# A change to a kernel

A Trainium2 kernel in raw Bass. Each change is traced through the code before it is run; then its result is given, and at the end why.

## The inputs

From the reference program:

~~~python
kernel_name = 'mk_prb_d2_jaxref_r8_1374e3'
~~~

The reference program's inputs, by name, type and shape:

~~~text
L0_attn_x: float32 [32, 256, 128]
L0_attn_W_qkv: float32 [128, 384]
L0_attn_W_out: float32 [128, 128]
L0_ffn_router_w: float32 [64, 128]
L0_ffn_e_bias: float32 [64]
L0_ffn_Wg: float32 [64, 128, 64]
L0_ffn_Wu: float32 [64, 128, 64]
L0_ffn_Wd: float32 [64, 64, 128]
L0_ffn_SWg: float32 [128, 128]
L0_ffn_SWu: float32 [128, 128]
L0_ffn_SWd: float32 [128, 128]
L1_attn_Wq: float32 [128, 128]
L1_attn_bq: float32 [128]
L1_attn_Wk: float32 [128, 128]
L1_attn_bk: float32 [128]
L1_attn_Wv: float32 [128, 128]
L1_attn_bv: float32 [128]
L1_attn_Wm1: float32 [256, 128]
L1_attn_bm1: float32 [128]
L1_attn_Wm2: float32 [128, 128]
L1_attn_bm2: float32 [128]
L1_attn_Wo: float32 [256, 128]
L1_attn_bo: float32 [128]
L1_ffn_gate_w: float32 [8, 128]
L1_ffn_w1: float32 [8, 256, 128]
L1_ffn_w2: float32 [8, 128, 256]
L1_ffn_w3: float32 [8, 256, 128]
~~~

## The kernel

This version passes the check below. Parts that the changes do not touch are left out, as marked.

~~~python
from contextlib import ExitStack
import concourse.bass as bass
import numpy as np
from concourse import mybir
FP32 = mybir.dt.float32
FP32R = mybir.dt.float32r
INT32 = mybir.dt.int32
ALU = mybir.AluOpType
ACT = mybir.ActivationFunctionType
AX = mybir.AxisListType.X
P = 128
SEQ = 256
TOKENS = 32 * SEQ
CHUNK = 512
ROWS = CHUNK // P
SEQS = CHUNK // SEQ
CHUNKS = TOKENS // CHUNK
HEADS, HEAD = 16, 8
ROPE_BASE = 500000.0
EXPERTS0, FF0, GROUPS0, TOP_GROUPS0, TOP0, SCALE0 = 64, 64, 8, 4, 8, 2.5
EXPERTS1, FF1, TOP1 = 8, 256, 2
WINDOW, TOP_KEYS = 4, 8
PAIRS0 = EXPERTS0 * FF0 // P
TILES0 = PAIRS0 + 1
HALVES1 = FF1 // P
PARTS1 = EXPERTS1 * HALVES1
FAR = -1.0e30
CHOSEN = -5.0e29
EPS_LN, EPS_DEN, EPS_W = 1e-5, 1e-6, 1e-20
KEYS = [(0, P), (P, SEQ)]
KEYCOLS = P + SEQ
STAGES_W = 10
DOWN_PART = 8
RING = 4
LAG0, LAG1 = 4, 3
TILES_UNDER_XS, TILES_UNDER_XST, TILES_UNDER_WEIGHTS = 8, 12, 22
HBUFS = 5
HI_BUFS, LO_BUFS, SPLIT_LATE = 1, 1, 3
COEF_TILES = 4
COEF_RING = 3
COEF_LOADS = PAIRS0 // COEF_TILES
TILES = CHUNKS * TILES0
SPARSE = CHUNKS - 1
SPARE1 = EXPERTS1 - 1
BLOCKS1 = TOP1 * SPARSE + SPARE1
REGION = SPARSE * CHUNK
SLOTS = EXPERTS1 * REGION + SPARE1 * CHUNK
SPARSE_UNITS = BLOCKS1 * HALVES1
UNITS1 = SPARSE_UNITS + PARTS1
STEPS = TILES + UNITS1 + 8
ROW1 = P + 2
COMBINE = UNITS1 - 3
COMBINED = STEPS - TILES - COMBINE
KEY0 = 1 << 17
BUFS1 = 5
XPLACES = 8
XBUFS = 3
YRING = 7
ATTENTION0 = [(1, "keys0"), (2, "k_rope"), (4, "q"), (5, "q_copy"), (6, "k_min"), (8, "q_cos"), (9, "q_sin"), (10, "q_min"),
              (12, "feat_exp"), (13, "q_feat"), (14, "k_feat"), (16, "kvsum"), (17, "kvmask"), (19, "num0"), (20, "num1"), (20, "mix0"),
              (24, "mix1"), (26, "mixT")]
FINISH0 = [(4, "yT"), (5, "y_add")]
ROUTE0 = [(0, "stats0"), (2, "norm0"), (4, "xT0"), (5, "x_lo0"), (8, "vr0"), (8, "vr1"), (9, "score"),
          (18, "choice"), (18, "pair4"), (19, "pair2"), (20, "pair1"), (21, "gtop"), (22, "gstrike"), (23, "groups"), (24, "top8"),
          (25, "strike"), (26, "weigh"), (28, "coefT")]
ROUTE0_SECOND = [(at + 2 if at < 10 else at + 1 if at < 14 else at, what) for at, what in ROUTE0]
ROUTE1 = [(5, "stats1"), (7, "norm1"), (8, "xT1"), (9, "x_lo1"), (10, "vl0"), (10, "vl1"), (11, "top1"), (12, "gate_exp"), (23, "softmax"), (30, "select"),
          (31, "prefix"), (39, "rank"), (40, "key"), (41, "first2"), (42, "slot"), (43, "send0"), (45, "send1"), (47, "send2"), (48, "send3"),
          (49, "send4"), (51, "send5"), (53, "send6"), (54, "send7")]
ROUTE1_THEN = [(at, what) for at, what in ROUTE1 if not what.startswith("send")] + [(43 + n, f"send{n}") for n in range(TOP1 * ROWS)]
ROUTE1_LAST = [(5, "stats1"), (7, "norm1"), (8, "xT1"), (9, "x_lo1"), (10, "vl0"), (10, "vl1"), (11, "top1"), (12, "gate_exp"), (14, "softmax"), (15, "select"),
               (16, "prefix"), (17, "rank"), (18, "key"), (19, "first2"), (20, "slot"), (20, "table"), (21, "send0"), (21, "send1"), (22, "send2"), (22, "send3"),
               (23, "send4"), (23, "send5"), (24, "send6"), (24, "send7")]
ROUTE1_DENSE = [(5, "stats1"), (7, "norm1"), (8, "xT1"), (9, "x_lo1"), (10, "vl0"), (10, "vl1"), (11, "top1"), (12, "gate_exp"), (23, "softmax"), (28, "select"),
                (30, "gates"), (33, "gatesT")]
ATTENTION1 = [(10, "q1"), (11, "v1"), (12, "s0"), (13, "s0_mask"), (13, "s1"), (14, "s1_mask"), (15, "top"), (16, "strike0"), (17, "strike1"),
              (18, "attend_exp"), (21, "sum0"), (22, "sum1"), (23, "p0"), (23, "near"), (24, "p1"), (24, "self"), (25, "add1"), (26, "hear1"), (26, "mixa"),
              (26, "add2"), (27, "hear2"), (27, "mixa_add"), (27, "add3"), (28, "hear3"), (28, "add4"), (29, "hear4"), (32, "mixl"), (32, "mixl_add")]
LATE1 = [(3, "near"), (3, "self"), (4, "mixa"), (4, "add1"), (5, "hear1"), (5, "mixa_add"), (5, "add2"), (6, "hear2"), (6, "add3"), (7, "hear3"),
         (7, "add4"), (8, "hear4"), (10, "mixl"), (11, "mixl_add")]
ATTENTION1_UNITS = [(at if what == "v1" else at + 2, what) for at, what in ATTENTION1 if what not in [late for _, late in LATE1]]
ATTENTION1_UNITS += [(SPARSE_UNITS + at, what) for at, what in LATE1]
PREP1 = [(28, "w1"), (29, "fold"), (30, "fold_lo"), (31, "zero")]
FIRST_ROWS = [(-5, "xsT", 0), (-4, "xs_lo", 0), (-3, "xsT", 1), (-2, "xs_lo", 1)]
PROLOGUE = ["stats0", "norm0", "split", "split", "xT0", "split", "x_lo0", "split", "vr0", "vr1", "split", "score", "split", "gate0", "gate1", "q", "q_copy",
            "choice", "pair4", "pair2", "pair1", "gtop", "gstrike", "groups", "top8", "strike", "weigh", "keys0",
            "coefT", "up0", "up1", "split", "split", "k_rope", "split", "k_min", "split"]
TILES_FIRST = 2
SPLITS_BEFORE = PROLOGUE.count("split")
SPLITS_FROM = 4
SPLITS1_FIRST, SPLITS1_EACH = 2, 2
SPLITS1 = [(14, "part0"), (16, "part1")]
EARLY0 = [(1, "q_cos"), (1, "q_sin"), (2, "q_min"), (5, "feat_exp"), (7, "q_feat"), (8, "k_feat"), (10, "kvsum"), (11, "kvmask"), (12, "num0"), (13, "num1"), (13, "mix0"),
          (14, "mix1"), (16, "mixT")]
TAKES = {"xT0": "x_lo0", "vr0": "score", "vr1": "score", "coefT": "coefT", "keys0": "keys0",
         "q": "q_copy", "kvsum": "kvmask", "num0": "mix0", "num1": "mix1", "mixT": "mixT", "yT": "y_add", "fold": "fold_lo",
         "xT1": "x_lo1", "vl0": "v1", "vl1": "v1", "rank": "key", "q1": "q1", "s0": "s0_mask", "s1": "s1_mask", "p0": "p0",
         "p1": "p1", "near": "near", "self": "add4", "mixa": "mixa_add", "mixl": "mixl_add", "xsT": "xs_lo", "ysT": "ys",
         "gatesT": "gatesT"}
def splits1(c):
    return SPLITS1_FIRST <= c < SPLITS1_FIRST + PARTS1 // SPLITS1_EACH
def make_plan():
    plan = [[] for _ in range(STEPS)]
    prologue = []
    n = 0
    for what in PROLOGUE:
        if what == "split":
            prologue.append((what, n))
            n += 1
        else:
            prologue.append((what, 0))
    for g in range(TILES):
        c, j = divmod(g, TILES0)
        steps = [(FINISH0, c - 1)] if c > 0 else []
        steps += [(ATTENTION0 if c > 0 else EARLY0, c)]
        steps += [(ROUTE0 if c > 0 else ROUTE0_SECOND, c + 1)] if c + 1 < CHUNKS else []
        steps += [(ROUTE1 if c < SPARSE else ROUTE1_LAST, c - 1), (ATTENTION1, c - 1)] if c > 0 else [(PREP1, 0)]
        steps += [(SPLITS1, c)] if splits1(c) else []
        plan[g] += [(what, c - 2) for at, what in (ROUTE1 if c < SPARSE else ROUTE1_THEN) if at == j + TILES0 and c > 1]
        plan[g] += [(what, key) for table, key in steps for at, what in table if at == j]
        if c == 0 and SPLITS_FROM <= g < TILES0 + SPLITS_FROM - SPLITS_BEFORE:
            plan[g].append(("split", g - SPLITS_FROM + SPLITS_BEFORE))
    for at, what, key in FIRST_ROWS:
        plan[TILES + at].append((what, key))
    for u, steps in enumerate(plan[TILES:]):
        t, f = divmod(u, HALVES1)
        if f == 0 and 3 <= t < BLOCKS1 + 3:
            steps += [("ys", t - 3)] + [(f"put{r}", t - 3) for r in range(ROWS)]
        if t + 2 < BLOCKS1:
            steps.append(("xs_lo" if f else "xsT", t + 2))
        if f == 1 and 2 <= t < BLOCKS1 + 2:
            steps.append(("ysT", t - 2))
        steps += [(what, CHUNKS - 1) for table in (FINISH0, ROUTE1_DENSE, ATTENTION1_UNITS) for at, what in table if at == u]
        steps += [("combine", c) for c in range(COMBINED) if u == COMBINE + c]
        steps += [(what, BLOCKS1) for at, what in ((3, "ysT"), (4, "last")) if u == UNITS1 - 1 + at]
    used, count, held, free = {}, [0, 0, 0], {}, [0, 1, 2]
    for g, steps in enumerate([prologue] + plan):
        for what, key in steps:
            if what in TAKES:
                assert free, (g - 1 - TILES, what, key, held)
                b = free.pop(0)
                used[what, key] = (b, count[b])
                count[b] += 1
                held.setdefault((TAKES[what], key), []).append(b)
            free += held.pop((what, key), [])
    return prologue, plan, used
def build_program(nc, x, ffn_w, att0_w, att0_f, att0_c, e_bias, att1_w, att1_f, att1_b, att1_c, common_c, out):
    ctx = ExitStack()
    with ctx:
        def sb(name, shape, dtype=FP32, within=ctx):
            return within.enter_context(nc.sbuf_tensor(name, [P] + list(shape), dtype))
        def sem(name):
            return ctx.enter_context(nc.semaphore(name))
        def dram(name, shape, dtype=FP32):
            return nc.dram_tensor(name, tuple(shape), dtype, kind="Internal").ap()
        slots_x = dram("slots_x", [SLOTS, ROW1])
        y_kept = dram("y_kept", [TOP1 * TOKENS + BLOCKS1 * CHUNK, P])
        x1_kept = dram("x1_kept", [CHUNKS, CHUNK, P])
        coef_kept = dram("coef_kept", [CHUNKS, EXPERTS0, CHUNK])
        gates_kept = dram("gates_kept", [EXPERTS1, CHUNK])
        w_kept = dram("w_kept", [PARTS1, P, 2 * 2 * P])
        xres = sb("xres", [RING, ROWS, P])
        xnT = sb("xnT", [2, 2, CHUNK], FP32R)
        xnT1 = sb("xnT1", [2, CHUNK], FP32R)
        coef = sb("coef", [ROWS, EXPERTS0])
        coefT = sb("coefT", [CHUNK // 2])
        coef_b = sb("coef_b", [COEF_RING, COEF_TILES, CHUNK])
        silu_h = sb("silu_h", [HBUFS, CHUNK])
        h_hi = sb("h_hi", [HI_BUFS, CHUNK], FP32R)
        h_lo = sb("h_lo", [LO_BUFS, CHUNK], FP32R)
        yT = sb("yT", [CHUNK])
        rows0 = sb("rows0", [CHUNK])
        rows1 = sb("rows1", [2, ROWS, ROW1])
        empty = sb("empty", [ROWS, ROW1])
        mix_a = sb("mix_a", [CHUNK])
        k_low = mix_a
        common = sb("common", [3 * P + 8 + 16 + 64 + BLOCKS1 + ROWS])
        ident, neg_before, neg_ones = common[:, 0:P], common[:, P:2 * P], common[:, 2 * P:3 * P]
        region0, steps16, upto8, numbers, row_of = (common[:, 3 * P + a:3 * P + b] for a, b in (
            (0, 8), (8, 24), (24, 88), (88, 88 + BLOCKS1), (88 + BLOCKS1, 88 + BLOCKS1 + ROWS)))
        w_out = sb("w_out", [P])
        stats = sb("stats", [2, ROWS, 6])
        mean_var = sb("mean_var", [2, ROWS, 2])
        rstd = sb("rstd", [2, ROWS])
        shift = sb("shift", [2, ROWS])
        minus_half = sb("minus_half", [ROWS])
        c0 = sb("att0_const", [P + 4 * SEQ + HEADS])
        same_head = c0[:, 0:P]
        cosq, sinq, cosk, sink = (c0[:, P + n * SEQ:P + (n + 1) * SEQ] for n in range(4))
        head_of = c0[:, P + 4 * SEQ:]
        w0 = sb("w0", [2, P], FP32R)
        w_kvr = sb("w_kvr", [2 * P + EXPERTS0])
        x_plain = sb("x_plain", [CHUNK])
        bias0 = sb("bias0", [EXPERTS0])
        kf = sb("kf", [CHUNK])
        qf = sb("qf", [CHUNK])
        q_turned = sb("q_turned", [CHUNK])
        tmp0 = sb("tmp0", [CHUNK])
        mix_rows = tmp0
        v0 = sb("v0", [2, ROWS, P + 1])
        kv = sb("kv", [SEQS, P + HEADS])
        den_inv = sb("den_inv", [ROWS * HEADS])
        score0 = sb("score0", [ROWS * EXPERTS0])
        sfc = sb("sfc", [ROWS * EXPERTS0])
        struck = sb("struck", [ROWS * EXPERTS0])
        hi4, lo4 = (struck[:, n * P:(n + 1) * P].rearrange("p (g e) -> p g e", e=4) for n in range(2))
        hi2, mi2, lo2 = (coef[:, n].rearrange("p (g e) -> p g e", e=2) for n in range(3))
        g_a = sb("g_a", [ROWS, GROUPS0])
        g_top = sb("g_top", [ROWS, 8])
        g_four = sb("g_four", [ROWS, 8])
        g_m = sb("g_m", [ROWS, GROUPS0])
        best0 = sb("best0", [ROWS, 8])
        wsum0 = sb("wsum0", [ROWS])
        causal = sb("causal", [KEYCOLS])
        w1 = sb("w1", [2, 3 * P], FP32R)
        w_vl = sb("w_vl", [P + EXPERTS1 + 2])
        w_local = sb("w_local", [P])
        b1 = sb("b1", [6])
        b_q, b_k, b_v, b_m1, b_m2, b_o = (b1[:, n:n + 1] for n in range(6))
        b_qk, b_qb = b_q, b_k
        q_key_bias = sb("q_key_bias", [ROWS])
        best1 = sb("best1", [ROWS, 8])
        top_neg = sb("top_neg", [ROWS])
        psum1 = sb("psum1", [ROWS])
        gate = sb("gate", [ROWS, EXPERTS1])
        gtop = sb("gtop", [ROWS, 8])
        gtwo = sb("gtwo", [ROWS, 8])
        gleft = sb("gleft", [ROWS, EXPERTS1])
        gsel = sb("gsel", [ROWS + 1, EXPERTS1])
        gsum = sb("gsum", [ROWS])
        gbefore = sb("gbefore", [ROWS + 1, EXPERTS1])
        left = sb("left", [EXPERTS1])
        gkey = sb("gkey", [ROWS, EXPERTS1])
        gkeys = sb("gkeys", [ROWS, 8])
        gmatch = sb("gmatch", [ROWS, TOP1, EXPERTS1])
        gw = sb("gw", [ROWS, TOP1])
        slot_of = sb("slot_of", [ROWS, TOP1], INT32)
        counted = sb("counted", [EXPERTS1, 16])
        tiles_e = sb("tiles_e", [EXPERTS1])
        upto = sb("upto", [EXPERTS1, EXPERTS1])
        ends = sb("ends", [EXPERTS1])
        past = sb("past", [BLOCKS1, EXPERTS1])
        expert_of = sb("expert_of", [BLOCKS1])
        begins = sb("begins", [BLOCKS1])
        y_to = sb("y_to", [XPLACES, ROWS], INT32)
        y_past = sb("y_past", [ROWS])
        y_row = sb("y_row", [XPLACES, ROWS])
        block_row = sb("block_row", [BLOCKS1], INT32)
        block_w = sb("block_w", [BLOCKS1], INT32)
        early = ExitStack()
        w_raw = sb("w_raw", [STAGES_W, 3, P], within=early)
        raw1 = sb("raw1", [4 * P + EXPERTS1], within=early)
        f1 = sb("f1", [4 * P], within=early)
        w_m2T, w_ol, w_og, w_kT = (f1[:, n * P:(n + 1) * P] for n in range(4))
        early.close()
        qT = sb("qT", [CHUNK])
        kT = sb("kT", [CHUNK])
        v1 = sb("v1", [CHUNK])
        scores = sb("scores", [SEQS, KEYCOLS])
        rest = sb("rest", [SEQS, KEYCOLS])
        near = sb("near", [SEQS, WINDOW + SEQ])
        at_msg = ExitStack()
        part_raw = sb("part_raw", [SPLITS1_EACH, 2, P], within=at_msg)
        part_split = sb("part_split", [SPLITS1_EACH, 2, 2, P], FP32R, within=at_msg)
        at_msg.close()
        msg = sb("msg", [3, CHUNK])
        ffn0 = ExitStack()
        w_two = sb("w_two", [PAIRS0 // 2, 5 * 2, P], FP32R, within=ffn0)
        w_last = sb("w_last", [2 * 2, P], FP32R, within=ffn0)
        w_dn = sb("w_dn", [PAIRS0 // 2 + 1, P], within=ffn0)
        ffn0.close()
        at_rows = ExitStack()
        xs = sb("xs", [XPLACES, ROWS, ROW1], within=at_rows)
        xsT = sb("xsT", [XBUFS, 2, CHUNK], FP32R, within=at_rows)
        at_rows.close()
        y_back = sb("y_back", [XPLACES * ROWS * ROW1 + XBUFS * 2 * CHUNK])[:, 0:YRING * TOP1 * CHUNK].rearrange("p (b k n) -> p b k n", b=YRING, k=TOP1)
        w_block = sb("w_block", [BUFS1, HALVES1, 2, 2, P], FP32R)
        w_down = sb("w_down", [BUFS1, HALVES1, P])
        ys = sb("ys", [BUFS1, ROWS, P])
        x1_back = sb("x1_back", [SPARSE - 6, CHUNK])
        raw0 = silu_h[:, :, :].rearrange("p a b -> p (a b)")[:, 0:P]
        def bank(name):
            return ctx.enter_context(nc.psum_tensor(name, [P, CHUNK], FP32))
        ps_gate = [bank("ps_gate0"), bank("ps_gate1")]
        ps_up = [bank("ps_up0"), bank("ps_up1")]
        ps_y = bank("ps_y")
        ps_side = [bank("ps_side0"), bank("ps_side1"), bank("ps_side2")]
        x_in = [sem(f"x_in{n}") for n in range(RING)]
        w_in = [sem(f"w_in{n}") for n in range(STAGES_W)]
        common_in, raw0_in, kvr_in, c0_in, w_out_in, bias0_in = (sem(n) for n in ("common_in", "raw0_in", "kvr_in", "c0_in", "w_out_in", "bias0_in"))
        w_dn_in = [sem(f"w_dn_in{n}") for n in range(PAIRS0 // 2 // DOWN_PART + 1)]
        raw1_in, causal_in, f1_in, b1_in = (sem(n) for n in ("raw1_in", "causal_in", "f1_in", "b1_in"))
        part_in, w_kept_out = sem("part_in"), sem("w_kept_out")
        zero_out, x1_out, gates_out, gates_in, x1_in, stored = (sem(n) for n in ("zero_out", "x1_out", "gates_out", "gates_in", "x1_in", "stored"))
        sent = [sem("sent0"), sem("sent1")]
        wb_in, wd_in = ([sem(f"{n}{b}") for b in range(BUFS1)] for n in ("wb_in", "wd_in"))
        xs_in, landed = ([sem(f"{n}{b}") for b in range(XPLACES)] for n in ("xs_in", "landed"))
        y_in = [sem(f"y_in{n}") for n in range(YRING)]
        pe_gate, pe_up, pe_down, pe_mix = (sem(n) for n in ("pe_gate", "pe_up", "pe_down", "pe_mix"))
        act_silu, act_y = (sem(n) for n in ("act_silu", "act_y"))
        dve_h1, dve_h = (sem(n) for n in ("dve_h1", "dve_h"))
        coef_out, coef_in = sem("coef_out"), [sem(f"coef_in{n}") for n in range(COEF_RING)]
        coef_first = [sem(f"coef_first{n}") for n in range(COEF_TILES)]
        act_whi, pool_wlo, act_part, pool_part = sem("act_whi"), sem("pool_wlo"), sem("act_part"), sem("pool_part")
        act_hhi, pool_hlo, pool_h = sem("act_hhi"), sem("pool_hlo"), sem("pool_h")
        side_done = [sem(f"side_done{n}") for n in range(3)]
        side_read = [sem(f"side_read{n}") for n in range(3)]
        dve_const, act_w0, dve_w0, pool_clear, pool_zero, act_w1, dve_w1, act_fold, dve_table = (
            sem(n) for n in ("dve_const", "act_w0", "dve_w0", "pool_clear", "pool_zero", "act_w1", "dve_w1", "act_fold", "dve_table"))
        act_plain, act_xhi0, act_xhi1 = (sem(n) for n in ("act_plain", "act_xhi0", "act_xhi1"))
        dve_var, pool_rstd, act_norm = ([sem(f"{n}{layer}") for layer in range(2)] for n in ("dve_var", "pool_rstd", "act_norm"))
        coef_rows = sem("coef_rows")
        pool_krope, pool_kmin, pool_qrope, pool_qmin = (
            sem(n) for n in ("pool_krope", "pool_kmin", "pool_qrope", "pool_qmin"))
        q_in, dve_qhalves = sem("q_in"), sem("dve_qhalves")
        act_kexp, act_qexp, act_qrelu, dve_kfeat, pool_qfeat = (
            sem(n) for n in ("act_kexp", "act_qexp", "act_qrelu", "dve_kfeat", "pool_qfeat"))
        dve_gate, act_gate, dve_sel, dve_slot, dve_gw, dve_gates, pool_mark, pool_before, dve_logit1, dve_strike1, act_attend, dve_sum, act_keys = (
            sem(n) for n in ("dve_gate", "act_gate", "dve_sel", "dve_slot", "dve_gw", "dve_gates", "pool_mark", "pool_before", "dve_logit1",
                                 "dve_strike1", "act_attend", "dve_sum", "act_keys"))
        dve_add, act_msg, pool_heard = (sem(n) for n in ("dve_add", "act_msg", "pool_heard"))
        act_xshi, dve_y_row, pool_y_to, dve_out, dve_last = (sem(n) for n in ("act_xshi", "dve_y_row", "pool_y_to", "dve_out", "dve_last"))
        dve_own = sem("dve_own")
        prologue, plan, used = make_plan()
        def done(what, key):
            b, n = used[what, key]
            return side_done[b], n + 1
        def read(what, key):
            b, n = used[what, key]
            return side_read[b], n + 1
        def wait_bank(eng, what, key):
            b, n = used[what, key]
            if n > 0:
                eng.wait_ge(side_read[b], n)
            return ps_side[b]
        def side_bank(what, key):
            return ps_side[used[what, key][0]]
        def f32(ap):
            return ap.bitcast(FP32)
        def seqs(ap):
            return ap.rearrange("p (s t) -> p s t", s=SEQS)
        def sent_all(eng, c):
            eng.wait_ge(sent[c % 2], 16 * TOP1 * ROWS * (c // 2 + 1))
        def x1_at(c):
            if c < SPARSE - 6:
                return x1_back[:, c]
            if c < SPARSE - 2:
                return coef_b[:, 2, c - SPARSE + 6]
            return (kf, qf)[c - SPARSE + 2][:, :]
        def pair(s):
            return range(2 * s, 2 * s + 2)
        def by_row(ap):
            return ap.rearrange("p (r e) -> p r e", r=ROWS)
        def flat(ap):
            return ap.rearrange("p r d -> p (r d)")
        def tile_of(g):
            return divmod(g, TILES0)
        def scaled_before(g):
            if g >= TILES:
                return CHUNKS * PAIRS0 + max(g - TILES - SPARSE_UNITS, 0)
            c, j = tile_of(g)
            return c * PAIRS0 + j
        def odd(g):
            return 0 <= g < TILES and g % TILES0 % 2 == 1
        def odd_before(g):
            c, j = tile_of(g)
            return c * (PAIRS0 // 2) + j // 2
        def odd_at(n):
            c, k = divmod(n, PAIRS0 // 2)
            return c * TILES0 + 2 * k + 1
        def by_pool(g):
            return TILES0 <= g < TILES and scaled(g) and not odd(g)
        def pool_coefs_before(g):
            c, j = tile_of(g)
            return max(c - 1, 0) * (PAIRS0 // 2) + (j + 1) // 2 if c > 0 else 0
        def dve_before(g):
            return scaled_before(g) - pool_coefs_before(g) if g < TILES else scaled_before(g) - (CHUNKS - 1) * (PAIRS0 // 2)
        def wait_coef(eng, g, wait):
            q, k = divmod(scaled_before(g), COEF_TILES)
            if q == 0:
                eng.wait_ge(coef_first[k], 2 * 16)
            elif wait:
                eng.wait_ge(coef_in[q % COEF_RING], 2 * 16 * (q // COEF_RING + (q % COEF_RING > 0)))
            return q, k
        def weights0(j):
            if j == TILES0 - 1:
                parts = w_last[:, :, :]
            else:
                parts = w_two[:, j // 2, 4:10] if j % 2 else w_two[:, j // 2, 0:4]
            return parts.rearrange("p (a b) d -> p a b d", b=2)
        def raw_of(n):
            return w_raw[:, n % STAGES_W, 0:2 + n % 2]
        def dense(g):
            return TILES + SPARSE_UNITS <= g < TILES + UNITS1
        def scaled(g):
            return dense(g) or g < TILES and g % TILES0 < PAIRS0
        ffn1_w = ffn_w[TILES0:]
        x_rows = x.rearrange("(c r p) d -> c p r d", r=ROWS, p=P)
        last_rows = out.rearrange("(c r p) d -> c p r d", r=ROWS, p=P)[CHUNKS - 1]
        out_rows = out.rearrange("(c p r) d -> c p (r d)", r=ROWS, p=P)
        y_rows = y_kept[0:TOP1 * TOKENS].rearrange("(k c p r) d -> c p k (r d)", k=TOP1, c=CHUNKS, p=P)
        place = [(s, at, width) for s in range(SEQS) for at, width in KEYS]
        MIX1 = [(2 * s + n, 2 * s + v, (s, k)) for s in range(SEQS) for n, v, k in ((0, 0, 0), (1, 0, 1), (1, 1, 2))]
        def sync(eng):
            def load_weights(n):
                eng.dma_start(raw_of(n), ffn_w[n, :, 0:(2 + n % 2) * P].rearrange("p (k d) -> p k d", k=2 + n % 2)).then_inc(w_in[n % STAGES_W], 16)
            def load_x(c):
                eng.dma_start(xres[:, c % RING], x_rows[c]).then_inc(x_in[c % RING], 16)
            def clear(c):
                if c == 0:
                    eng.wait_ge(pool_clear, 2)
                    eng.dma_start(slots_x[EXPERTS1 * REGION:].rearrange("(p m r) d -> p m (r d)", p=P, m=SPARE1),
                                  flat(empty).unsqueeze(1).to_broadcast([P, SPARE1, ROWS * ROW1])).then_inc(zero_out, 16)
                rows = slots_x[0:EXPERTS1 * REGION].rearrange("(e c p r) d -> c p e (r d)", e=EXPERTS1, c=SPARSE, p=P)[c]
                eng.wait_ge(zero_out, 16 * (c + 1))
                eng.dma_start(rows, flat(empty).unsqueeze(1).to_broadcast([P, EXPERTS1, ROWS * ROW1])).then_inc(zero_out, 16)
            load_x(0)
            eng.dma_start(raw0, att0_w[:, 0:P]).then_inc(raw0_in, 16)
            eng.dma_start(w_kvr[:, :], att0_w[:, P:]).then_inc(kvr_in, 16)
            eng.dma_start(common[:, :], common_c).then_inc(common_in, 16)
            for n in range(STAGES_W // 2):
                load_weights(n)
            eng.dma_start(bias0[:, :], e_bias.partition_broadcast(P)).then_inc(bias0_in, 16)
            for n in range(STAGES_W // 2, STAGES_W):
                load_weights(n)
            eng.dma_start(c0[:, :], att0_c).then_inc(c0_in, 16)
            load_x(1)
            even = ffn_w[0:PAIRS0, :, 2 * P:].rearrange("(n t) p d -> t p n d", t=2)[0]
            for n in range(PAIRS0 // 2 // DOWN_PART):
                these = slice(n * DOWN_PART, (n + 1) * DOWN_PART)
                eng.dma_start(w_dn[:, these], even[:, these]).then_inc(w_dn_in[n], 16)
            eng.dma_start(w_dn[:, PAIRS0 // 2], ffn_w[PAIRS0, :, 2 * P:]).then_inc(w_dn_in[-1], 16)
            def load_rest(n):
                if n == 15:
                    eng.dma_start(w_out[:, :], att0_f).then_inc(w_out_in, 16)
                elif n == TILES0 - 9:
                    eng.dma_start(raw1[:, :], att1_w).then_inc(raw1_in, 16)
                    eng.dma_start(f1[:, :], att1_f).then_inc(f1_in, 16)
                    eng.dma_start(b1[:, :], att1_b).then_inc(b1_in, 16)
                elif n == TILES0 - 6:
                    load_x(2)
                elif n == TILES0 - 3:
                    eng.dma_start(causal[:, :], att1_c).then_inc(causal_in, 16)
                    load_x(3)
            def keep_coef(c):
                eng.wait_ge(*read("coefT", c))
                blocks = coef_kept[c].rearrange("e (i h t) -> h e i t", h=2, t=P)
                for h in range(2):
                    eng.dma_start(blocks[h], coefT[h * EXPERTS0:(h + 1) * EXPERTS0, :].rearrange("p (i t) -> p i t", t=P)).then_inc(coef_out, 16)
                eng.wait_ge(coef_out, 2 * 16 * (c + 1))
            def load_coef_tile(k):
                rows = coef_kept[0].rearrange("(t h) n -> h t n", h=2)
                for h in range(2):
                    eng.dma_start(coef_b[h * FF0:(h + 1) * FF0, 0, k], rows[h, k].partition_broadcast(FF0)).then_inc(coef_first[k], 16)
            def turn_q(c):
                eng.wait_ge(*read("q", c))
                if c > 0:
                    eng.wait_ge(pool_qrope, c)
                for t in range(2):
                    eng.dma_start(q_turned[t * P // 2:(t + 1) * P // 2], qf[(1 - t) * P // 2:(2 - t) * P // 2]).then_inc(q_in, 16)
            split_first = [what for what, _ in prologue if what in ("split", "coefT")].index("coefT")
            loaded = 2
            for n in range(TILES0):
                if n == split_first:
                    turn_q(0)
                    keep_coef(0)
                    for k in range(COEF_TILES):
                        load_coef_tile(k)
                    load_coef(eng, 0, 1)
                tile = max(g for g, steps in enumerate([prologue] + plan) if ("split", n) in steps) - 1
                while loaded < COEF_LOADS and tile >= max(COEF_TILES * (loaded - COEF_RING + 1), 2):
                    load_coef(eng, 0, loaded)
                    loaded += 1
                eng.wait_ge(pool_wlo, n + 1)
                if n + STAGES_W < TILES0:
                    load_weights(n + STAGES_W)
                load_rest(n)
            while loaded < COEF_LOADS:
                load_coef(eng, 0, loaded)
                loaded += 1
            def keep_x1(c):
                eng.wait_ge(*read("mixl", c))
                eng.dma_start(x1_kept[c].rearrange("(r p) d -> p r d", p=P), xres[:, c % RING]).then_inc(x1_out, 16)
            def parts_of(c):
                first = SPLITS1_EACH * (c - SPLITS1_FIRST)
                return slice(first, first + SPLITS1_EACH)
            def load_parts(c):
                eng.dma_start(part_raw[:, :, :, :].rearrange("p n k d -> p n (k d)"),
                              ffn1_w[parts_of(c), :, 0:2 * P].rearrange("n p d -> p n d")).then_inc(part_in, 16)
            def keep_parts(c):
                eng.wait_ge(pool_part, SPLITS1_EACH * (c - SPLITS1_FIRST + 1))
                eng.dma_start(w_kept[parts_of(c)].rearrange("n p d -> p n d"),
                              f32(part_split[:, :, :, :, :]).rearrange("p n a b d -> p n (a b d)")).then_inc(w_kept_out, 16)
            def load_x1(c):
                eng.dma_start(x1_at(c), x1_kept[c].rearrange("(p r) d -> p (r d)", r=ROWS)).then_inc(x1_in, 16)
            def load_y(c):
                if c >= YRING:
                    eng.wait_ge(dve_out, c - YRING + 1)
                eng.dma_start(y_back[:, c % YRING], y_rows[c]).then_inc(y_in[c % YRING], 16)
            def store_out(c):
                eng.wait_ge(dve_out, c + 1)
                eng.dma_start(out_rows[c], x1_at(c)).then_inc(stored, 16)
# ... lines 503 to 566 left out
        def load_coef(eng, c, k):
            q = c * COEF_LOADS + k
            if q >= COEF_RING:
                then, j = divmod(COEF_TILES * (q - COEF_RING + 1), PAIRS0)
                eng.wait_ge(dve_h, dve_before(then * TILES0 + j))
                if then > 0:
                    eng.wait_ge(pool_h, pool_coefs_before(then * TILES0 + j))
            rows = coef_kept[c].rearrange("(t h) n -> h t n", h=2)
            for h in range(2):
                eng.dma_start(coef_b[h * FF0:(h + 1) * FF0, q % COEF_RING],
                              rows[h, k * COEF_TILES:(k + 1) * COEF_TILES].partition_broadcast(FF0)).then_inc(coef_in[q % COEF_RING], 16)
        def load_rows(eng, t):
            if t >= XPLACES:
                eng.wait_ge(*read("ysT", t - XPLACES))
            row = eng.value_load(block_row[0:1, t:t + 1], min_val=0, max_val=SLOTS - CHUNK)
            eng.dma_start(flat(xs[:, t % XPLACES]), slots_x[bass.ds(row, CHUNK)].rearrange("(p r) d -> p (r d)", p=P)).then_inc(xs_in[t % XPLACES], 16)
        def load_weights1(eng, t):
            if t >= BUFS1:
                eng.wait_ge(pe_down, TILES + HALVES1 * (t - BUFS1 + 1))
            if t < BLOCKS1:
                part = eng.value_load(block_w[0:1, t:t + 1], min_val=0, max_val=PARTS1 - HALVES1)
                mine = bass.ds(part, HALVES1)
            else:
                mine = slice(HALVES1 * (t - BLOCKS1), HALVES1 * (t - BLOCKS1 + 1))
            eng.dma_start(f32(w_block[:, t % BUFS1]).rearrange("p h a b d -> p h (a b d)"),
                          w_kept[mine].rearrange("h p d -> p h d")).then_inc(wb_in[t % BUFS1], 16)
            eng.dma_start(w_down[:, t % BUFS1], ffn1_w[mine, :, 2 * P:].rearrange("h p d -> p h d")).then_inc(wd_in[t % BUFS1], 16)
        def tensor(eng):
            def mm3(dst, w, m, start=True, stop=True):
                eng.matmul(dst, w[0], m[0], start=start, stop=False)
                eng.matmul(dst, w[1], m[0], start=False, stop=False)
                return eng.matmul(dst, w[0], m[1], start=False, stop=stop)
            def halves(key):
                return xnT[:, key % 2, 0], xnT[:, key % 2, 1]
            def halves1():
                return xnT1[:, 0], xnT1[:, 1]
            def w1_part(n):
                return w1[:, 0, n * P:(n + 1) * P], w1[:, 1, n * P:(n + 1) * P]
            def transposes(ps, rows, n=ROWS):
                for r in range(n):
                    ins = eng.transpose(ps[:, r * P:(r + 1) * P], rows[:, r * P:(r + 1) * P], ident)
                return ins
            def first_products(g):
                c, j = tile_of(g)
                gu = weights0(j)
                eng.wait_ge(*read("xT0", c))
                if c == 0:
                    eng.wait_ge(pool_wlo, j + 1)
                if g >= 2:
                    eng.wait_ge(act_silu, g - 1)
                mm3(ps_gate[g % 2][:, :], (gu[:, 0, 0], gu[:, 0, 1]), halves(c)).then_inc(pe_gate)
                if g >= 2:
                    eng.wait_ge(dve_h1, g - 1)
                mm3(ps_up[g % 2][:, :], (gu[:, 1, 0], gu[:, 1, 1]), halves(c)).then_inc(pe_up)
            def h_ready(g):
                if by_pool(g):
                    eng.wait_ge(pool_h, pool_coefs_before(g) + 1)
                elif scaled(g):
                    eng.wait_ge(dve_h, dve_before(g) + 1)
                else:
                    eng.wait_ge(dve_h1, g + 1)
            def last_products(g):
# ... lines 629 to 634 left out
                if odd(g):
                    n, w = odd_before(g), weights0(j)[:, 2]
                    hi, lo = h_hi[:, n % HI_BUFS], h_lo[:, n % LO_BUFS]
                    eng.wait_ge(act_hhi, n + 1)
                    eng.matmul(ps_y[:, :], w[:, 0], hi, start=False, stop=False)
# ... lines 640 to 664 left out
            def last_of_unit(u):
                g = TILES + u
                t, f = divmod(u, HALVES1)
                h_ready(g)
                eng.wait_ge(wd_in[t % BUFS1], 16 * (t // BUFS1 + 1))
                first, last = (u == SPARSE_UNITS, u == UNITS1 - 1) if dense(g) else (f == 0, f == HALVES1 - 1)
                if first:
                    eng.wait_ge(act_y, CHUNKS + t)
                eng.matmul(ps_y[:, :], w_down[:, t % BUFS1, f], silu_h[:, g % HBUFS], start=first, stop=last).then_inc(pe_down)
# ... lines 674 to 819 left out
            def keep(ins):
                own[0] += 1
                ins.then_inc(dve_own)
            def wait_own():
                eng.wait_ge(dve_own, own[0])
            def times_coef(g):
                if scaled(g) and not by_pool(g):
                    s = g % HBUFS
                    eng.wait_ge(dve_h1, g + 1)
                    if dense(g):
                        eng.wait_ge(gates_in, 2 * 16)
                        q, k = divmod((g - TILES - SPARSE_UNITS) // HALVES1, COEF_TILES)
                    else:
                        q, k = wait_coef(eng, g, g % TILES0 % COEF_TILES == (0 if g < TILES0 else 1))
                    eng.tensor_tensor(silu_h[:, s], coef_b[:, q % COEF_RING, k], silu_h[:, s], ALU.mult).then_inc(dve_h)
            def times_up(g):
                s = g % HBUFS
                eng.wait_ge(act_silu, g + 1)
                eng.wait_ge(pe_up, g + 1)
                eng.tensor_tensor(silu_h[:, s], ps_up[g % 2][:, :], silu_h[:, s], ALU.mult).then_inc(dve_h1)
            def layer_stats(layer, c):
                for r in range(ROWS):
                    ins = eng.bn_stats(stats[:, layer, r], xres[:, c % RING, r])
                keep(ins)
                wait_own()
                for r in range(ROWS):
                    ins = eng.bn_aggr(mean_var[:, layer, r], stats[:, layer, r])
                keep(ins)
                wait_own()
                eng.tensor_scalar(rstd[:, layer], mean_var[:, layer, :, 1], EPS_LN, None, ALU.add)
                eng.tensor_scalar(shift[:, layer], mean_var[:, layer, :, 0], -1.0, None, ALU.mult).then_inc(dve_var[layer])
# ... lines 851 to 1192 left out
            def combine(c):
                if c == 0:
                    eng.wait_ge(x1_in, 16 * SPARSE)
                eng.wait_ge(y_in[c % YRING], 16 * (c // YRING + 1))
                keep(eng.tensor_tensor(x1_at(c), y_back[:, c % YRING, 0], x1_at(c), ALU.add))
                wait_own()
                eng.tensor_tensor(x1_at(c), y_back[:, c % YRING, 1], x1_at(c), ALU.add).then_inc(dve_out)
# ... lines 1200 to 1218 left out
        def scalar(eng):
            def silu(g):
                s = g % HBUFS
                if g >= HBUFS:
                    eng.wait_ge(pe_down, g - HBUFS + 1)
                else:
                    eng.wait_ge(dve_w0, 1)
                eng.wait_ge(pe_gate, g + 1)
                eng.activation(silu_h[:, s], ps_gate[g % 2][:, :], ACT.Silu).then_inc(act_silu)
            def h_round(g):
                n = odd_before(g)
                eng.wait_ge(dve_h, dve_before(g) + 1)
                if n >= HI_BUFS:
                    eng.wait_ge(pe_down, odd_at(n - HI_BUFS) + 1)
                eng.copy(h_hi[:, n % HI_BUFS], silu_h[:, g % HBUFS]).then_inc(act_hhi)
            def y_out(c):
                if c > 0:
                    eng.wait_ge(*done("yT", c - 1))
                eng.wait_ge(pe_down, (c + 1) * TILES0)
                eng.copy(yT[:, :], ps_y[:, :]).then_inc(act_y)
            def ys_out_of_bank(t):
                eng.wait_ge(*(done("ysT", t - 1) if t > 0 else done("yT", CHUNKS - 1)))
                eng.wait_ge(pe_down, TILES + (HALVES1 * (t + 1) if t < BLOCKS1 else UNITS1))
                eng.activation(yT[:, :], ps_y[:, :], ACT.Identity, bias=b_o).then_inc(act_y)
            def layer_norm(layer, c):
                rows = rows0[:, :].rearrange("p (r d) -> p r d", r=ROWS) if layer == 0 else rows1[:, c % 2, :, 0:P]
                eng.wait_ge(pool_rstd[layer], 2 * (c + 1))
                for r in range(ROWS):
                    ins = eng.activation(rows[:, r], xres[:, c % RING, r], ACT.Identity, bias=shift[:, layer, r:r + 1],
                                         scale=rstd[:, layer, r:r + 1])
                ins.then_inc(act_norm[layer])
# ... lines 1250 to 1387 left out
            for g in range(STEPS):
                u = g - LAG1 - TILES
                if 0 <= g - LAG0 < TILES and (g - LAG0 + 1) % TILES0 == 0:
                    y_out((g - LAG0 + 1) // TILES0 - 1)
                if odd(g - SPLIT_LATE):
                    h_round(g - SPLIT_LATE)
                if TILES_FIRST <= g < TILES + UNITS1:
                    silu(g)
# ... lines 1396 to 1401 left out
        def gpsimd(eng):
# ... lines 1403 to 1487 left out
            def times_coef(g):
                s = g % HBUFS
                eng.wait_ge(dve_h1, g + 1)
                q, k = wait_coef(eng, g, g % TILES0 % COEF_TILES == 0)
                eng.tensor_tensor(silu_h[:, s], coef_b[:, q % COEF_RING, k], silu_h[:, s], ALU.mult).then_inc(pool_h)
            def h_rest(g):
                n = odd_before(g)
                eng.wait_ge(act_hhi, n + 1)
                if n >= LO_BUFS:
                    eng.wait_ge(pe_down, odd_at(n - LO_BUFS) + 1)
                eng.tensor_tensor(h_lo[:, n % LO_BUFS], silu_h[:, g % HBUFS], f32(h_hi[:, n % HI_BUFS]), ALU.subtract).then_inc(pool_hlo)
            eng.memset(empty[:, :, :], 0.0).then_inc(pool_clear)
            for n, (what, key) in enumerate(prologue):
# ... lines 1501 to 1505 left out
            for g in range(STEPS):
                if odd(g - SPLIT_LATE):
                    h_rest(g - SPLIT_LATE)
                if by_pool(g - 1):
                    times_coef(g - 1)
# ... lines 1511 to 1514 left out
        def _(eng):
            sync(eng)
        @block.tensor
        def _(eng):
            tensor(eng)
        @block.vector
        def _(eng):
            vector(eng)
        @block.scalar
        def _(eng):
            scalar(eng)
        @block.gpsimd
        def _(eng):
            gpsimd(eng)
def halves_of_heads():
    return np.arange(P).reshape(HEADS, 2, HEAD // 2).transpose(1, 0, 2).reshape(P)
def shape_constants():
# ... lines 1532 to 1543 left out
    angle = np.tile(np.concatenate([freqs, freqs], 1), (1, HEADS))
# ... lines 1545 to 1555 left out
    return tuple(np.ascontiguousarray(t.astype(np.float32)) for t in (common, att0, att1))
def kernel(**inputs):
# ... lines 1558 to 1563 left out
    def paired(w):
        return w.reshape(pairs, 2, P, FF0).transpose(0, 2, 1, 3).reshape(pairs, P, P)
    tiles0 = cat([paired(a["L0_ffn_Wg"]), paired(a["L0_ffn_Wu"]), a["L0_ffn_Wd"].reshape(pairs, P, P)], 2)
    shared = cat([a["L0_ffn_SWg"], a["L0_ffn_SWu"], a["L0_ffn_SWd"]], 1)[None]
    def halves(w):
        return w.reshape(PARTS1, P, P).transpose(0, 2, 1)
# ... lines 1570 to 1586 left out
    args = [nc.dram_tensor(f"in_{k}", v.shape, mybir.dt.from_np(v.dtype), kind="ExternalInput").ap() for k, v in arrays.items()]
    out = nc.dram_tensor("out", (TOKENS, P), FP32, kind="ExternalOutput").ap()
# ... lines 1589 to 1592 left out
~~~

## The check

Each version is built for the chip and then run in the instruction-level simulator with its race detector on. The run must end, and the outputs must be finite and agree with the reference within bounds. A version can fail by a data race, a semaphore race, a deadlock, NaN or inf, wrong values, a read of memory that it has not written, or a refusal by the build. The simulator fills memory that was never written with NaN and refuses most reads of bytes that still belong to an earlier tile.

## Change 1, to the kernel above

~~~diff
--- before.py
+++ after.py
@@ -35,7 +35,7 @@
 LAG0, LAG1 = 4, 3
 TILES_UNDER_XS, TILES_UNDER_XST, TILES_UNDER_WEIGHTS = 8, 12, 22
 HBUFS = 5
-HI_BUFS, LO_BUFS, SPLIT_LATE = 1, 1, 3
+HI_BUFS, LO_BUFS, SPLIT_LATE = 2, 2, 2
 COEF_TILES = 4
 COEF_RING = 3
 COEF_LOADS = PAIRS0 // COEF_TILES
@@ -166,8 +166,6 @@
         coefT = sb("coefT", [CHUNK // 2])
         coef_b = sb("coef_b", [COEF_RING, COEF_TILES, CHUNK])
         silu_h = sb("silu_h", [HBUFS, CHUNK])
-        h_hi = sb("h_hi", [HI_BUFS, CHUNK], FP32R)
-        h_lo = sb("h_lo", [LO_BUFS, CHUNK], FP32R)
         yT = sb("yT", [CHUNK])
         rows0 = sb("rows0", [CHUNK])
         rows1 = sb("rows1", [2, ROWS, ROW1])
@@ -277,6 +275,10 @@
         w_block = sb("w_block", [BUFS1, HALVES1, 2, 2, P], FP32R)
         w_down = sb("w_down", [BUFS1, HALVES1, P])
         ys = sb("ys", [BUFS1, ROWS, P])
+        at_back = ExitStack()
+        h_hi = sb("h_hi", [HI_BUFS, CHUNK], FP32R, within=at_back)
+        h_lo = sb("h_lo", [LO_BUFS, CHUNK], FP32R, within=at_back)
+        at_back.close()
         x1_back = sb("x1_back", [SPARSE - 6, CHUNK])
         raw0 = silu_h[:, :, :].rearrange("p a b -> p (a b)")[:, 0:P]
         def bank(name):
~~~

### Trace

1. The diff, hunk by hunk.
- Hunk 1: `HI_BUFS` and `LO_BUFS` go from 1 to 2 and `SPLIT_LATE` from 3 to 2. This touches the slot indices `n % HI_BUFS` and `n % LO_BUFS`, the `pe_down` waits in `h_round` and `h_rest`, and the step at which ScalarE and GpSimd issue them.
- Hunk 2: `h_hi` and `h_lo` leave the permanent allocations.
- Hunk 3: both are allocated in `at_back`, [2, 512] FP32R each, and freed before `x1_back` ([9, 512] fp32) is allocated.

2. Aliasing. The earlier overlays (`at_msg` then `msg`, `at_rows` then `y_back`) put the next allocation on the freed bytes. Each h tensor is 2·512·4 = 4096 B per partition. So `h_hi` covers `x1_back[:, 0:2]` and `h_lo` covers `x1_back[:, 2:4]`. `x1_back` is 18432 B and contains both. The permanent footprint drops by 4096 B, so the peak does not grow here.

3. What lies under `x1_back`? After `ffn0.close()`, `y_back`, `w_block`, `w_down`, `ys` and `x1_back` are laid from the base of `w_two`. Bytes per partition:
- `w_two` = 32/2 · 10 · 128 · 4 = 81920 (PAIRS0 = 64·64/128 = 32).
- `w_last` = 4·128·4 = 2048, offsets 81920 to 83968.
- `w_dn` = 17·128·4 = 8704, offsets 83968 to 92672.
- `y_back` = (8·4·130 + 3·2·512)·4 = (4160 + 3072)·4 = 28928.
- `w_block` = 5·2·2·2·128·4 = 20480, ending at 49408.
- `w_down` = 5·2·128·4 = 5120, ending at 54528.
- `ys` = 5·4·128·4 = 10240, ending at 64768.

The constants agree: one pair in `w_two` is 5120 B. `xs` (16640 B) spans 4 pairs = 8 tiles, `xsT` ends at 28928, 6 pairs = 12 tiles, and 54528 needs 11 pairs = 22 tiles. These match `TILES_UNDER_XS, TILES_UNDER_XST, TILES_UNDER_WEIGHTS = 8, 12, 22`, which confirms the overlay on `w_two`.

4. Placement of the h tensors. `h_hi` sits at 64768 to 68864 and `h_lo` at 68864 to 72960, both inside `w_two`.
- Pair 12 spans 61440 to 66560, pair 13 spans 66560 to 71680, pair 14 starts at 71680.
- `h_hi` slot 0 (64768 to 66816) begins 3328 B into pair 12, in part 6. `weights0(25)` reads parts `4:10`, so these are tile 25's up and down weights, plus the start of tile 26's gate weights.
- `h_hi` slot 1 and `h_lo` cover the rest of pair 13 (tiles 26, 27) and parts 0 to 2 of pair 14 (tile 28).

5. Lifetimes. `x1_back` is used only by `load_x1` and `combine`, late in layer 1. The h tensors are written for every odd tile of layer 0, g = 1 to 526. `w_two` is split once in chunk 0 and read by `first_products` in all 16 chunks through `weights0(j)`. The two uses overlap in time for the whole of layer 0.

6. Chunk 0 by hand. `SPLITS_BEFORE` counts 9 splits in `PROLOGUE`. `plan[g]` then splits tile g − 4 + 9 = g + 5, so tile 25 is split at g = 20, 26 at 21, 27 at 22, 28 at 23.
- `h_round(1)` at step 3 writes slot 0, `h_round(3)` at step 5 writes slot 1, before those splits.
- `h_round(17)` (n = 8, slot 0) is issued at step 19. The split of tile 25 at step 20 then writes over most of slot 0.
- TensorE reads `hi` for tile 17 in `last_products(17)` after `act_hhi >= 9`, and `h_rest(17)` reads it on GpSimd after the same wait.
- Does the split's high-half write wait for those reads? The split code is left out of the printed lines. The printed waits that protect h slots are only `pe_down` inside `h_round` and `h_rest`; the weight split signals `act_whi` and `pool_wlo` and had no h bytes to guard before.
- After the split, `h_round(21)` (n = 10) writes slot 0 again, so `first_products(25)` reads `w_two` bytes last written as `h_hi`. That is certain, but later.

7. Which access comes first? Earlier h writes and reads are consistent: `h_round` n waits `pe_down >= odd_at(n − 2) + 1`; for n = 2 that is `odd_at(0) + 1 = 2`, closing tile 1's read. The first conflicting access is a split write at step 20. ScalarE writes high halves, the even parts; GpSimd writes the low ones. Slot 0 covers parts 6 (half), 7, 8, 9 of pair 12, so both engines write it. TensorE's read of tile 17 lags by about `LAG0` = 4, step 21. The split at step 20 cannot know `pe_down >= 18`: `silu(20)` waits only `pe_down >= 16`, and `h_round(17)` waits `odd_at(6) + 1 = 14`. The write under the name `w_two` is thus unordered with TensorE's read of `h_hi` slot 0. If the split lands first, that read finds `w_two` bytes; either way the pair has no ordering.

8. `SPLIT_LATE = 2`. At step g ScalarE issues `h_round(g − 2)`, waiting for `dve_h` of tile g − 2, which needs only `silu(g − 2)`, already issued. No cycle forms from the printed lines.

9. Ranking. The overlay on live weights makes failure certain. First met is the step 20 split write against the unordered read of `h_hi` slot 0, a data race. A refused read of another tensor's bytes is the close second, then wrong values. The forecast is a data race.

Verdict before the run: it fails with a data race (chance of passing: 2 in 100).

### Result

The version failed with a data race.

~~~text
RaceCondition: Single-core race (core 0)
WRITE(w_two) without proper synchronization with prior op READ(h_hi) which is Pool instruction #50, but this WRITE is only synchronized with Pool instructions through #44.
Prior Instruction I-23810 :  PL TensorTensor wait:S[pe_down]>=14 out=[dt.float32r@h_lo_set:[[1024, 128], [1, 512]]] in=[dt.float32@silu_h_set+1024:[[2560, 128], [1, 512]], dt.float32@h_hi_set:[[1024, 128], [1, 512]]] op=AluOpType.subtract  update:S[pool_hlo]++1
Current Instruction I-19687 : ACT TensorCopy wait:S[w_in5]>=48 out=[dt.float32r@w_two_set+15872:[[20480, 128], [256, 3], [1, 128]]] in=[dt.float32@w_raw_set+1920:[[3840, 128], [1, 384]]]  update:S[act_whi]++1
~~~

## Trying a fix

Steps 6 and 7 found it: ACT's `w_in5` >= 48 is tile 25's split, Pool's `pe_down` >= 14 is `h_rest(17)` reading `h_hi`. Repair needs bytes off live `w_two`; `h_hi` takes both permanent slots' 4096 bytes, and `h_lo` goes in place into `silu_h`, unread afterwards.

~~~diff
--- before.py
+++ after.py
@@ -167,4 +167,5 @@
         coef_b = sb("coef_b", [COEF_RING, COEF_TILES, CHUNK])
         silu_h = sb("silu_h", [HBUFS, CHUNK])
+        h_hi = sb("h_hi", [HI_BUFS, CHUNK], FP32R)
         yT = sb("yT", [CHUNK])
         rows0 = sb("rows0", [CHUNK])
@@ -276,8 +277,4 @@
         w_down = sb("w_down", [BUFS1, HALVES1, P])
         ys = sb("ys", [BUFS1, ROWS, P])
-        at_back = ExitStack()
-        h_hi = sb("h_hi", [HI_BUFS, CHUNK], FP32R, within=at_back)
-        h_lo = sb("h_lo", [LO_BUFS, CHUNK], FP32R, within=at_back)
-        at_back.close()
         x1_back = sb("x1_back", [SPARSE - 6, CHUNK])
         raw0 = silu_h[:, :, :].rearrange("p a b -> p (a b)")[:, 0:P]
@@ -637,5 +634,5 @@
                 if odd(g):
                     n, w = odd_before(g), weights0(j)[:, 2]
-                    hi, lo = h_hi[:, n % HI_BUFS], h_lo[:, n % LO_BUFS]
+                    hi, lo = h_hi[:, n % HI_BUFS], silu_h[:, g % HBUFS].bitcast(FP32R)
                     eng.wait_ge(act_hhi, n + 1)
                     eng.matmul(ps_y[:, :], w[:, 0], hi, start=False, stop=False)
@@ -1498,5 +1495,5 @@
                 if n >= LO_BUFS:
                     eng.wait_ge(pe_down, odd_at(n - LO_BUFS) + 1)
-                eng.tensor_tensor(h_lo[:, n % LO_BUFS], silu_h[:, g % HBUFS], f32(h_hi[:, n % HI_BUFS]), ALU.subtract).then_inc(pool_hlo)
+                eng.tensor_tensor(silu_h[:, g % HBUFS].bitcast(FP32R), silu_h[:, g % HBUFS], f32(h_hi[:, n % HI_BUFS]), ALU.subtract).then_inc(pool_hlo)
             eng.memset(empty[:, :, :], 0.0).then_inc(pool_clear)
             for n, (what, key) in enumerate(prologue):
~~~

No h tensor lies under `w_two` now, and the footprint equals the passing kernel's. `h_rest` follows `h_round` through `act_hhi`, and `silu(g + 5)` waits for tile g's `pe_down`, so the in-place low half is kept until its matmul. Risks: a left-out line that names `h_lo` or reads `silu_h` for an odd tile, a build rule against float32r reads of a float32 tensor, and a deadlock from the earlier `SPLIT_LATE`. A pass is more likely than not. Chance of passing: 72 in 100.

The patched version was refused by the build.

~~~text
DOES NOT COMPILE: [INTERNAL_ERROR] [NCC_INLA001] Unhandled exception with message: === BIR verification failed ===
Reason: Instruction output is consumed by FP32r matmult I-2448 but is not rounded to FP32r
Instruction: I-53
Opcode: DMACopy
Instruction Source: (DMACopy: I-53)Source Kernel "kernel:"File "kernel.py",line 417
Output index: 0
Argument AP:
Access Pattern: [[2560,128],[1,128]]
Offset: 0
Memory Location: {silu_h}@SB<0,49280>(128x10240)#Internal DebugInfo: <silu_h||[128, 5, 512]>
[cut]
~~~

### A second try, on top of the first

The run shows that the first patch fell short: the build refused it before any simulation, so nothing yet speaks against the first cause or the in-place plan. The message names matmul I-2448, which reads `silu_h` as float32r, and output I-53, a DMA of 128 elements at offset 0 of location `silu_h`: `raw0`, the load of `att0_w[:, 0:P]`. It writes plain float32; the rest is cut. The float32r view made that location a rounded one for all its producers, likely `silu` too. The kernel already keeps float32r and float32 data on the same bytes under two names, as `part_split` and `msg`. A repair needs that form: a float32r tensor `h_lo` of `HBUFS` slots, freed just before `silu_h` takes its bytes, named by `h_rest` and `last_products`.

~~~diff
--- before.py
+++ after.py
@@ -166,4 +166,7 @@
         coefT = sb("coefT", [CHUNK // 2])
         coef_b = sb("coef_b", [COEF_RING, COEF_TILES, CHUNK])
+        at_silu = ExitStack()
+        h_lo = sb("h_lo", [HBUFS, CHUNK], FP32R, within=at_silu)
+        at_silu.close()
         silu_h = sb("silu_h", [HBUFS, CHUNK])
         h_hi = sb("h_hi", [HI_BUFS, CHUNK], FP32R)
@@ -634,5 +637,5 @@
                 if odd(g):
                     n, w = odd_before(g), weights0(j)[:, 2]
-                    hi, lo = h_hi[:, n % HI_BUFS], silu_h[:, g % HBUFS].bitcast(FP32R)
+                    hi, lo = h_hi[:, n % HI_BUFS], h_lo[:, g % HBUFS]
                     eng.wait_ge(act_hhi, n + 1)
                     eng.matmul(ps_y[:, :], w[:, 0], hi, start=False, stop=False)
@@ -1495,5 +1498,5 @@
                 if n >= LO_BUFS:
                     eng.wait_ge(pe_down, odd_at(n - LO_BUFS) + 1)
-                eng.tensor_tensor(silu_h[:, g % HBUFS].bitcast(FP32R), silu_h[:, g % HBUFS], f32(h_hi[:, n % HI_BUFS]), ALU.subtract).then_inc(pool_hlo)
+                eng.tensor_tensor(h_lo[:, g % HBUFS], silu_h[:, g % HBUFS], f32(h_hi[:, n % HI_BUFS]), ALU.subtract).then_inc(pool_hlo)
             eng.memset(empty[:, :, :], 0.0).then_inc(pool_clear)
             for n, (what, key) in enumerate(prologue):
~~~

`h_lo` and `silu_h` have equal size and the same start, so slot `g % HBUFS` is one place under both names, and the footprint stays that of the passing kernel. The only printed writer of `h_lo` is `h_rest`, with a float32r output, so the refusal should go. What remains is a left-out reader of `silu_h` for an odd tile, an overlap rule of the build for differently named operands, or a deadlock from the earlier `SPLIT_LATE`. The order of accesses looks closed. Chance of passing: 80 in 100.

The patched version passed the check.

The run confirms that the bytes, the aliasing and the left-out lines fit together in the simulator; the patched version was not run on a chip. The patch cures the fault without added order. `HI_BUFS` and `SPLIT_LATE` stay at 2. The two-slot `h_lo` ring is given up for the five `silu_h` slots, so `h_lo` no longer needs the `LO_BUFS` wait in `h_rest`. `h_round` also makes the same wait before it signals `act_hhi`, because `HI_BUFS` equals `LO_BUFS`. That nothing else reads those slots was a guess at left-out lines.

## Why change 1 failed

The rule comes from the code and the race message: tensors may share bytes only if no value still to be read under one name is overwritten under the other, and conflicting accesses under the two names are ordered. `h_lo` and `silu_h` in the passing patch are used over the same period and keep this rule slot by slot. Before the change, both h tensors had permanent bytes. The refusal shows a separate build rule: here the output of the `raw0` load, which the build took to be consumed by a float32r matmul, had to be rounded. It counted the `raw0` load under the name `silu_h`, and it accepted the same bytes once the matmul read them under the name `h_lo`. A chip would be harmed (not run): the Trainium skill, "Trainium Architecture — The Big Picture", says engines synchronize only through semaphores, and `h_round(21)` overwrites split weights on any schedule.

The trace in hindsight. Steps 3 and 4 decided it: the message confirms the overlay on pair 12.

Step 6, "counts 9 splits", is false: `PROLOGUE` holds 10, so tile g + 6 is split, tiles 25 to 28 at g = 19 to 22. Steps 6, 7 and 9 repeat "step 20": it is step 19, the step of `h_round(17)`, and `silu(19)` waits `pe_down >= 15`. Step 5's "used only by `load_x1` and `combine`" is false: `store_out` also reads `x1_back` through `x1_at(c)`. Step 8's "needs only `silu(g − 2)`" is too narrow: `times_up` also waits on `pe_up`, and `times_coef` reads `coef_b` behind `wait_coef`.

Step 7 paired the write with TensorE's read, guessing its lag from left-out lines. The message names GpSimd's read, which step 6 lists. It also settles step 6's doubt: the split, left out, is not ordered after that read. The later overwrite by `h_round(21)` comes from the same overlay, which the patched version lacks.

To carry over. When a change moves a tensor into a temporary allocation scope, add up the byte offsets back to the earliest closed scope under it, not just to the next allocation. Check for every tensor on those bytes that no value still needed under one name is overwritten under another, and that waits or explicit drains separate the conflicting accesses.
